# A change to a kernel

A Trainium2 kernel in raw Bass. Each change is traced through the code before it is run; then its result is given, and at the end why.

## The inputs

From the reference program:

~~~python
kernel_name = 'mk_gps_d1_gnn_r32_6f88d7'
~~~

The reference program's inputs, by name, type and shape:

~~~text
x: float32 [625, 256]
src: int32 [20625]
dst: int32 [20625]
edge_attr_64: float32 [20625, 64]
L0_gnn_Wn: float32 [3, 256, 256]
L0_gnn_bn: float32 [3, 256]
L0_gnn_We: float32 [3, 64, 256]
L0_gnn_be: float32 [3, 256]
L0_gnn_Wc: float32 [3, 512, 256]
L0_gnn_bc: float32 [3, 256]
L0_gnn_gamma: float32 [3, 256]
L0_gnn_beta: float32 [3, 256]
L0_mix_t: float32 [4]
L0_mix_w_qkv: float32 [256, 384]
L0_mix_mem_kv: float32 [2, 4, 32, 4]
L0_mix_w_out: float32 [128, 256]
L0_mix_b_out: float32 [256]
L0_mix_g_out: float32 [256]
L0_mix_g_pre: float32 [256]
L0_ffn_w1s: float32 [255, 256]
L0_ffn_b1s: float32 [255]
L0_ffn_w2s: float32 [255, 256, 256]
L0_ffn_b2s: float32 [255, 256]
~~~

## The kernel

This version passes the check below. Parts that the changes do not touch are left out, as marked.

~~~python
import numpy as np
import concourse.bass as bass
from concourse import mybir
from contextlib import ExitStack
F32 = mybir.dt.float32
BF16 = mybir.dt.bfloat16
F16 = mybir.dt.float16
I32 = mybir.dt.int32
ALU = mybir.AluOpType
ACT = mybir.ActivationFunctionType
AX = mybir.AxisListType
N = 625
D = 256
TP = 128
NT = 5
R = NT * TP
LAST = N - 4 * TP
DE = 64
EC = DE + 3
EP = 125
EB = 2 * EP
NB = 83
EG = 6
NG = -(-NB // EG)
HR = 6
ED = 3
WX = 22
JX = WX * NT
BD = 512 // NT
E_TAIL = 6 * 512 + (N - 6 * BD) * NT
NL = 3
H, DH, MEM = 4, 32, 4
HID = H * DH
LEVELS = 8
NODES = 2 ** LEVELS - 1
LEAVES = 2 ** (LEVELS - 1)
WIN = 64
NW = 10
RING = 68
PAIRS = RING // 2
EARLY = 25
NS = 16
HEAD = 8
NLHS = 5
SUM_BANKS = (0, 1, 2, 3, 5, 6)
NSEC = 4
RU = 12
EPS_LN = 1e-5
EPS_NORM = 1e-12
SORTED = range(1, LEVELS)
ORDER = (6, 3, 1, 4, 7, 2, 5)
PLACE = {l: t for t, l in enumerate(ORDER)}
FIXED = {l: [n for n in range(2 ** l) if n < HEAD or n % 2] for l in SORTED}
MOVED = {l: 2 ** l - len(FIXED[l]) for l in SORTED}
UNITS = {l: MOVED[l] + NW - 1 for l in SORTED}
BASE = {l: sum(UNITS[m] for m in ORDER[:PLACE[l]]) for l in SORTED}
BASE2 = {l: sum(len(FIXED[m]) for m in ORDER[:PLACE[l]]) for l in SORTED}
PAIR0 = {l: sum(2 ** (m - 1) for m in ORDER[:PLACE[l]]) for l in SORTED}
U = sum(UNITS.values())
U2 = sum(len(f) for f in FIXED.values())
COLS = {l: slice(BASE[l], BASE[l] + UNITS[l]) for l in SORTED}
HALF = ((0, 512), (512, R))
LG_AT = ((5, 0), (5, NODES), (6, 0), (6, NODES), (7, 0))
B2_AT = tuple([(1, k) for k in range(2, 9)] + [(2, k) for k in range(4, 7)])
UPPER = [(l, k) for l in ORDER for k in range(UNITS[l]) if k < len(FIXED[l]) or (l, k) in B2_AT]
UP = {lk: n for n, lk in enumerate(UPPER)}
UP_FIXED = [UP[l, k] for l in ORDER for k in range(len(FIXED[l]))]
Z2_AT = ((4, 0), (7, 0), (5, 0), (4, D), (7, D))
TOP_V = (NW - 1) * WIN * 1025
TOP_PE = (RING - 1) * 4096 + (NW - 1) * D
class Chain:
    def __init__(self, eng, sem):
        self.eng, self.sem, self.n = eng, sem, 0
    def __call__(self, ins):
        ins.then_inc(self.sem, 1)
        self.n += 1
    def wait(self):
        self.eng.wait_ge(self.sem, self.n)
STEP_E = round(EB * N / ((NB - 0.5) * EB) * 2 ** 13)
SHIFT_E = 16
BASE_E = STEP_E // 2 - (WX - 1) * 2 ** 12 + SHIFT_E * 2 ** 13
def first_column(b):
    return max(0, min(N - WX, (b * STEP_E + BASE_E >> 13) - SHIFT_E))
def pieces(c0, c1, step):
    cuts = [c0] + [c for c in range(step, N, step) if c0 < c < c1] + [c1]
    return list(zip(cuts[:-1], cuts[1:]))
def rows(i):
    return TP if i < NT - 1 else LAST
def graph_layer(nc, x, src, dst, edge, Wn, bn, We, be, Wc, bc, gamma, beta, w_qkv, mem_kv, w_out, b_out, g_out,
                g_pre, w1s, b1s, w2s, b2s, out):
    ctx = ExitStack()
    with ctx:
        def sem(name):
            return ctx.enter_context(nc.semaphore(name))
        def sb(name, shape, dt=F32):
            return ctx.enter_context(nc.sbuf_tensor(name, shape, dt))
        def part(region, at, p, *dims):
            n = int(np.prod(dims))
            names = "abcd"[:len(dims)]
            flat = region[0:p, at:at + n]
            if len(dims) == 1:
                return flat
            return flat.rearrange(f"p ({' '.join(names)}) -> p {' '.join(names)}", **dict(zip(names, dims)))
        def part16(region, at, p, dt, *dims):
            n = int(np.prod(dims))
            names = "abcd"[:len(dims)]
            flat = region[0:p, at:at + n // 2].bitcast(dt)
            if len(dims) == 1:
                return flat
            return flat.rearrange(f"p ({' '.join(names)}) -> p {' '.join(names)}", **dict(zip(names, dims)))
        reg = sb("reg", [128, 25768 + 14232])
        xin = part(reg, 25768 + 12824, 128, NT, D)
# ... lines 113 to 120 left out
        ident = sb("ident", [128, 128])
        ones = sb("ones", [128, 128])
        ones_b = sb("ones_b", [128, 128], BF16)
        zeros_b = sb("zeros_b", [128, 512], BF16)
        below = sb("below", [128, 128], BF16)
        iota = sb("iota", [128, R], F16)
        row0 = sb("row0", [128, 1])
        kk = sb("kk", [128, U])
# ... lines 129 to 133 left out
        w0 = sb("w0", [NB, 2])
# ... lines 135 to 170 left out
        vrow = part(reg_m, 768, 13, D)
        bd = part(reg_m, 1024, HID, HID)
        bhot = part16(reg_q, 0, EP, BF16, HR * EG, 128, 2)
        qkv = part(reg_q, 7680, 128, NT, 3 * HID)
        qT = part(reg_q, 9600, HID, R)
        small = reg_q[:, 10240:11740]
# ... lines 177 to 182 left out
        we = part(reg_r, 21648, DE, NL, D)
# ... lines 184 to 193 left out
        iota2 = part16(reg, 16900, 128, F16, 128, 2)
# ... lines 195 to 205 left out
        AT = part(reg_q, 0, 128, NT, R)
# ... lines 207 to 211 left out
        ET = part(reg_q, 7680, EC, R)
# ... lines 213 to 240 left out
        lhs = part(reg_w, 4672, 128, NLHS, 2, WIN)
# ... lines 242 to 246 left out
        ps = ctx.enter_context(nc.psum_tensor("ps", [128, 8, 512], F32))
        ps_flat = ps[:, :, :].rearrange("p b c -> p (b c)")
        lg_pairs = ps[:, 5:7, 0:2 * NODES].rearrange("p b (t n) -> p b t n", t=2)
        in_x = [sem(f"in_x{i}") for i in range(NT)]
        in_idx, in_vec, in_we, in_bc, in_wq, in_mkv, in_wo, in_w1s, in_late = (
            sem(n) for n in ("in_idx", "in_vec", "in_we", "in_bc", "in_wq", "in_mkv", "in_wo", "in_w1s",
                             "in_late"))
        in_wn = [sem(f"in_wn{l}") for l in range(NL)]
        in_wc = [sem(f"in_wc{l}") for l in range(NL)]
        in_ed = [sem(f"in_ed{b}") for b in range(ED)]
        in_ring = [sem(f"in_ring{b}") for b in range(NS)]
        s_out = sem("stored")
        v_chain, s_chain, g_chain = sem("v_chain"), sem("s_chain"), sem("g_chain")
        x_pad, made = sem("x_pad"), sem("made")
        MADE = {n: i + 1 for i, n in enumerate((
            "ident", "lhs", "ones", "w0", "iota", "iota2", "below", "row0", "kk", "ones_b", "zeros_b", "bd",
            "er_ones", "ids", "row65"))}
        idx_ready, p_idx, idx_T, tabs_e = sem("idx_ready"), sem("p_idx"), sem("idx_T"), sem("tabs_e")
        p_vec, lhs_cols, p_we, s_we = sem("p_vec"), sem("lhs_cols"), sem("p_we"), sem("s_we")
        p_wnT, s_wnT, p_raug, s_raug, p_w12, s_w12 = (sem(n) for n in (
            "p_wnT", "s_wnT", "p_raug", "s_raug", "p_w12", "s_w12"))
        var_r, s_rstd, xn_ready, p_xnT, s_hT, wq_ready = (sem(n) for n in (
            "var_r", "s_rstd", "xn_ready", "p_xnT", "s_hT", "wq_ready"))
        ss_ready, s_nrm, s16_ready, p_qkv, s_qkv = (sem(n) for n in ("ss_ready", "s_nrm", "s16_ready", "p_qkv", "s_qkv"))
        p_att, v_mkv, v_km, v_sub, s_exp = (sem(n) for n in ("p_att", "v_mkv", "v_km", "v_sub", "s_exp"))
        P_ATT = {n: i + 1 for i, n in enumerate(("mkv", "kT", "kmax", "context", "sums", "qT", "values"))}
# ... lines 273 to 279 left out
        AT_V = {b: n + 1 for n, b in enumerate((0, 2, 4, 6))}
        AT_S = {b: n + 1 for n, b in enumerate((1, 3, 5))}
# ... lines 282 to 290 left out
        TABS = {n: i + 1 for i, n in enumerate(("steps", "nodes", "addresses"))}
# ... lines 292 to 296 left out
        def loads_of(p):
            return (in_ring[p % NS], 16 * (p // NS + 1))
        def level_of(p):
            return [l for l in ORDER if PAIR0[l] <= p][-1]
        def last_step(p):
            l = level_of(p)
            if MOVED[l] == 0:
                return BASE[l] + UNITS[l]
            return BASE[l] + max(p - PAIR0[l] + 6, HEAD + 1)
        def blocks(g):
            return range(g * EG, min((g + 1) * EG, NB))
        def registers(ap, engine, top):
            _, values = nc.values_load_multi_w_load_instructions(
                ap, engines=[engine], min_val=0, max_val=top,
                skip_runtime_bounds_check_because="tables of columns that are clamped where they are made")
            return values
        def within(value, top):
            return nc.s_assert_within(value, 0, top,
                                      skip_runtime_bounds_check_because="fields of packed tables, clamped where they are made")
        block = ctx.enter_context(nc.Block())
        def edge_group(e, g):
            to, sem_ = raw[:, g % ED, :].rearrange("p (b c) -> p b c", b=EG), in_ed[g % ED]
            n = len(blocks(g)) - (g == NG - 1)
            frm = edge[g * EG * EB:(g * EG + n) * EB, :].rearrange("(b p c) f -> p b (c f)", p=EP, c=2)
            e.dma_start(to[0:112, 0:n, :], frm[0:112]).then_inc(sem_, 16)
            e.dma_start(to[112:EP, 0:n, :], frm[112:EP]).then_inc(sem_, 16)
            if g == NG - 1:
                last = edge[(NB - 1) * EB:(NB - 1) * EB + EP, :]
                e.dma_start(to[0:63, n, 0:DE], last[0:EP:2]).then_inc(sem_, 16)
                e.dma_start(to[63:EP, n, 0:DE], last[1:EP:2]).then_inc(sem_, 16)
        def raw_loaded(g):
            return (in_ed[g % ED], 32 * (g // ED + 1) + (32 if g == NG - 1 else 0))
        def at_bank(b):
            d0, d1 = b * BD, min((b + 1) * BD, N)
            return (AT[:, :, d0:d1].rearrange("p t d -> p d t"),
                    ps[:, b, 0:(d1 - d0) * NT].rearrange("p (d t) -> p d t", t=NT))
        @block.sync
        def _(e):
            for i in (1, 3):
                e.dma_start(xin[:, i, :], x[i * TP:(i + 1) * TP, :]).then_inc(in_x[i], 16)
            e.dma_start(vrow[12:13, :], g_pre.unsqueeze(0)).then_inc(in_vec, 16)
            for r, v in enumerate((bn, be, gamma, beta)):
                e.dma_start(vrow[3 * r:3 * r + 3, :], v).then_inc(in_vec, 16)
            e.dma_start(we, We.rearrange("l p d -> p l d")).then_inc(in_we, 16)
            ends = ((1, dst), (0, src))
            for j, v in ends:
# ... lines 343 to 374 left out
            def pair(p):
                l = level_of(p)
                n0 = 2 ** l - 1 + 2 * (p - PAIR0[l])
                e.dma_start(ring[:, p % PAIRS, :].rearrange("p (n c) -> p n c", n=2),
                            w2s[n0:n0 + 2].rearrange("n (p k) d -> p n (k d)", p=128)
                            ).then_inc(in_ring[p % NS], 16)
# ... lines 381 to 408 left out
        def _(e):
            c = Chain(e, g_chain)
            e.memset(xin[96:128, NT - 1, :], 0.0).then_inc(x_pad, 1)
            e.wait_ge(x_pad, 1)
            c(e.memset(ident[:, :], 0.0))
            c.wait()
            e.affine_select(out=ident[:, :], in_=ident[:, :], compare_op=ALU.not_equal, fill=1.0, base=0,
                            pattern=[[-1, 128]], channel_multiplier=1).then_inc(made, 1)
            c(e.memset(lhs_e, 0.0))
            e.memset(lhs_n, 0.0).then_inc(made, 1)
            e.memset(ones[:, :], 1.0).then_inc(made, 1)
            e.iota(w0_i[:, 0:1], [[0, 1]], base=BASE_E, channel_multiplier=STEP_E).then_inc(made, 1)
            e.iota(iota[:, :], [[1, R]], base=0, channel_multiplier=0,
                   allow_small_or_imprecise_dtypes=True).then_inc(made, 1)
            e.iota(iota2, [[1, 128], [0, 2]], base=0, channel_multiplier=0,
                   allow_small_or_imprecise_dtypes=True).then_inc(made, 1)
            c(e.memset(below[:, :], 1.0))
            c.wait()
            e.affine_select(out=below[:, :], in_=below[:, :], compare_op=ALU.is_gt, fill=0.0, base=0,
                            pattern=[[1, 128]], channel_multiplier=-1).then_inc(made, 1)
            e.iota(row0[:, :], [[0, 1]], base=0, channel_multiplier=1,
                   allow_small_or_imprecise_dtypes=True).then_inc(made, 1)
            c(e.iota(bound[:, :], [[0, 1]], base=WIN, channel_multiplier=WIN, allow_small_or_imprecise_dtypes=True))
            c(e.iota(twice[:, :], [[0, 1]], base=HEAD, channel_multiplier=2, allow_small_or_imprecise_dtypes=True))
            c(e.memset(Mw[:, :], 0.0))
            for l in SORTED:
                ins = e.iota(kk[:, COLS[l]], [[2, UNITS[l]]], base=HEAD, channel_multiplier=0,
                             allow_small_or_imprecise_dtypes=True)
                if l < LEVELS - 1:
                    c(ins)
                else:
                    ins.then_inc(made, 1)
            e.memset(ones_b[:, :], 1.0).then_inc(made, 1)
            e.memset(zeros_b[:, :], 0.0).then_inc(made, 1)
            c(e.memset(bd, 0.0))
            c.wait()
            for h in range(H):
                ins = e.memset(bd[h * DH:(h + 1) * DH, h * DH:(h + 1) * DH], DH ** -0.5)
                if h < H - 1:
                    c(ins)
                    c.wait()
                else:
                    ins.then_inc(made, 1)
            e.wait_ge(made, MADE["bd"])
            c(e.memset(er[:, 2 * NB - 1, 0:DE], 0.0))
            e.memset(er[:, :, DE:EC], 1.0).then_inc(made, 1)
            c(e.iota(ids[:, :, 0], [[0, NT]], base=0, channel_multiplier=1, allow_small_or_imprecise_dtypes=True))
            c.wait()
            e.iota(ids[:, :, 1], [[TP, NT]], base=0, channel_multiplier=0,
                   allow_small_or_imprecise_dtypes=True).then_inc(made, 1)
            e.tensor_scalar(row65[:, :], row0[:, :], DE + 0.5, None, ALU.is_gt).then_inc(made, 1)
            e.wait_ge(acc_ready, 1)
            c(e.memset(ET[0:DE, N:R], 0.0))
            c.wait()
            e.memset(ET[DE:EC, N:R], 1.0).then_inc(ET_ones, 1)
            e.wait_ge(ET_ones, 1)
            e.wait_ge(edges_end, 1)
# ... lines 466 to 471 left out
            e.affine_select(out=sel, in_=sel, compare_op=ALU.is_ge, fill=0.0, base=2,
                            pattern=[[3, LEVELS], [0, 128]], channel_multiplier=-1).then_inc(pool_tabs, 1)
            c(e.memset(tab_v[:, :], 0))
            c(e.memset(below_f, 1.0))
            c.wait()
            e.affine_select(out=below_f, in_=below_f, compare_op=ALU.is_gt, fill=0.0, base=0,
                            pattern=[[1, 128]], channel_multiplier=-1).then_inc(below_ready, 1)
            for l in SORTED:
                ins = e.memset(first[:, COLS[l]], float(2 * PAIR0[l] % RING))
# ... lines 481 to 526 left out
                e.wait_ge(os_ready, 4 * (j // 2 + 1))
                e.indirect_dma_start(out[:, :], bass.IndirectOffsetOnAxis(token[:, j:j + 1], 0), os_[:, j, :], None,
                                     bounds_check=N - 1, oob_is_err=False, compute_op=ALU.add).then_inc(s_out, 16)
        @block.scalar
        def _(e):
            c = Chain(e, s_chain)
            for i in (0, 2):
                e.dma_start(xin[:, i, :], x[i * TP:(i + 1) * TP, :]).then_inc(in_x[i], 16)
            e.wait_ge(x_pad, 1)
            e.dma_start(xin[0:112, NT - 1, :], x[4 * TP:4 * TP + 112, :]).then_inc(in_x[NT - 1], 16)
            e.dma_start(xin[112:LAST, NT - 1, :], x[4 * TP + 112:N, :]).then_inc(in_x[NT - 1], 16)
            e.dma_start(wq, w_qkv.rearrange("(k p) d -> p k d", p=128)).then_inc(in_wq, 16)
            def features(g):
                if g == 0:
                    e.wait_ge(made, MADE["er_ones"])
                e.wait_ge(*raw_loaded(g))
                n = 2 * len(blocks(g)) - (g == NG - 1)
                e.copy(er[:, 2 * g * EG:2 * g * EG + n, 0:DE],
                       raw[:, g % ED, 0:n * DE].rearrange("p (n f) -> p n f", f=DE)).then_inc(er_ready, 1)
            def wn_T(l):
                e.wait_ge(p_wnT, l + 1)
                e.copy(WnT[:, l % 2, :, :], ps[:, 5, :].rearrange("p (f k) -> p f k", f=2)).then_inc(s_wnT, 1)
            def raug(l):
                e.wait_ge(p_raug, l + 1)
                e.copy(rhs_aug[0:66, l, :], ps[0:66, 6, 0:D]).then_inc(s_raug, 1)
            def w12(l):
                for k in range(2):
                    e.wait_ge(p_w12, 2 * l + k + 1)
                    e.copy(W12[:, k, l, :], ps[:, 4 + 3 * k, :]).then_inc(s_w12, 1)
            def z2_first(i):
                e.wait_ge(l_z2, i + 1)
                e.copy(z2_0[:, i, :], ps[:, Z2_AT[i][0], Z2_AT[i][1]:Z2_AT[i][1] + D]).then_inc(l_z2e, 1)
            e.wait_ge(made, MADE["ones"])
            c(e.activation(small[:, 0:1], ones[:, 0:1], ACT.Sqrt))
            e.wait_ge(var_r, 1)
            e.activation(rstd[:, :], rv[:, 1, :], ACT.Sqrt).then_inc(s_rstd, 1)
            e.wait_ge(ss_ready, 1)
            e.activation(small[:, 16:16 + NT], small[:, 8:8 + NT], ACT.Sqrt).then_inc(s_nrm, 1)
            for i in range(NT):
                e.wait_ge(p_xnT, i + 1)
                e.copy(hT[:, :, i * TP:(i + 1) * TP],
                       ps[:, 2 + i % 2, 0:2 * TP].rearrange("p (k t) -> p k t", k=2)).then_inc(s_hT, 1)
            e.wait_ge(p_we, 1)
            e.copy(lhs_e[:, :, :, 0:DE].rearrange("p f l c -> p l f c"),
                   ps[:, 7, 0:NL * 2 * DE].rearrange("p (l f c) -> p l f c", l=NL, f=2)).then_inc(s_we, 1)
            e.wait_ge(s16_ready, 1)
            for i in range(NT):
                e.wait_ge(p_qkv, i + 1)
                e.activation(qkv[:, i, :], ps[:, i % 2, 0:3 * HID], ACT.Copy,
                             scale=small[:, 24 + i:25 + i]).then_inc(s_qkv, 1)
            wn_T(0)
            e.wait_ge(p_idx, 1)
            e.wait_ge(idx_T, 1)
            c(e.copy(idxT[:, :, :, :].rearrange("p j b q -> p j q b"),
                     ps[0:EP, 2, 0:6 * NB].rearrange("p (j q b) -> p j q b", j=3, q=2)))
            e.wait_ge(tabs_e, 1)
# ... lines 583 to 588 left out
            e.wait_ge(v_sub, 1)
            e.activation(qkv[:, :, 0:HID], qkv[:, :, 0:HID], ACT.Exp).then_inc(s_exp, 1)
            e.wait_ge(v_sub, 2)
            e.activation(small[0:MEM, 200:200 + HID], small[0:MEM, 200:200 + HID], ACT.Exp).then_inc(s_exp, 1)
            e.wait_ge(v_sub, 3)
            e.activation(qkv[:, :, HID:2 * HID], qkv[:, :, HID:2 * HID], ACT.Exp).then_inc(s_exp, 1)
            features(1)
            w12(1)
# ... lines 597 to 611 left out
            for i in range(NT):
                e.wait_ge(v_mo, i + 1)
                e.activation(sq[:, i, :], acc[:, i, :], ACT.Square,
                             accum_out=small[:, 740 + i:741 + i]).then_inc(s_sq, 1)
            e.wait_ge(s_sq, NT)
            e.activation(small[:, 740:740 + NT], small[:, 740:740 + NT], ACT.Sqrt).then_inc(s_sq, 1)
            for g in range(5, NG):
                features(g)
# ... lines 620 to 622 left out
            def at_part(b):
                at_to, at_frm = at_bank(b)
                e.copy(at_to, at_frm).then_inc(at_ready_s, 1)
            def c_part(n):
                c0, c1 = HALF[n]
                e.wait_ge(p_c, n + 1)
                e.copy(c_row[:, c0:c1], ps[:, 7, 0:c1 - c0]).then_inc(c_ready, 1)
# ... lines 630 to 639 left out
                def relu(i):
                    e.wait_ge(l_t, l * NT + i + 1)
                    for k in range(2):
                        ins = e.activation(hT[:, k, i * TP:(i + 1) * TP], ps[:, 5 + i % 3, k * TP:(k + 1) * TP], ACT.Relu,
                                           bias=vecT[:, k, 9 + l:10 + l], scale=vecT[:, k, 6 + l:7 + l])
                        if k == 0:
                            c(ins)
                        else:
                            ins.then_inc(l_hT, 1)
# ... lines 649 to 656 left out
            def cut(q, n, frm):
                i0, i1 = (0, NT - 1, NT)[n:n + 2]
                e.copy(xp[:, q, i0:i1, :], frm[:, i0:i1, :]).then_inc(x_cut, 1)
            e.wait_ge(l_r, NL * NT + 1)
            e.activation(rstd[:, 0:NT - 1], rv[:, 1, 0:NT - 1], ACT.Sqrt).then_inc(l_sq, 1)
            def x_T(i):
                e.wait_ge(p_xnT, NT + i + 1)
                e.copy(hT[:, :, i * TP:(i + 1) * TP],
                       ps[:, i, 0:2 * TP].rearrange("p (k t) -> p k t", k=2)).then_inc(s_hT, 1)
# ... lines 666 to 689 left out
            for i in range(NT):
                e.activation(root[:, i, :], ps[:, i, D:2 * D], ACT.Copy, scale=gw[:, i, 0:1]).then_inc(s_root, 1)
            def sorted_tokens(m):
                k, (c0, c1) = m // 2, HALF[m % 2]
                e.wait_ge(p_sort, m + 1)
                e.copy(xsT[:, k, c0:c1], ps[:, m, 0:c1 - c0]).then_inc(s_sort, 1)
# ... lines 696 to 727 left out
        def _(e):
            c = Chain(e, v_chain)
            for i in range(NT):
                e.wait_ge(in_x[i], 16 if i < NT - 1 else 32)
                c(e.bn_stats(stats[:, i, :], xin[:, i, :]))
            c.wait()
# ... lines 734 to 737 left out
            c.wait()
            e.reciprocal(rv[:, 1, :], rv[:, 0, :]).then_inc(var_r, 1)
            e.wait_ge(var_r, 1)
            e.scalar_tensor_tensor(out=small[:, 8:8 + NT], in0=mv[:, :, 1], scalar=float(D), in1=rv[:, 1, :],
                                   op0=ALU.mult, op1=ALU.mult).then_inc(ss_ready, 1)
            e.wait_ge(s_rstd, 1)
            for i in range(NT):
                e.tensor_scalar(acc[:, i, :], xin[:, i, :], mv[:, i, 0:1], rstd[:, i:i + 1], ALU.subtract,
                                ALU.mult).then_inc(xn_ready, 1)
            e.wait_ge(p_vec, 1)
            c(e.tensor_copy(vecT[:, :, :], ps[:, 6, 0:26].rearrange("p (k v) -> p k v", k=2)))
            e.wait_ge(in_wq, 16)
            c.wait()
            for k in range(2):
                e.tensor_scalar(wq[:, k, :], wq[:, k, :], vecT[:, k, 12:13], None, ALU.mult).then_inc(wq_ready, 1)
            e.wait_ge(made, MADE["lhs"])
            c(e.tensor_tensor(lhs_e[:, :, :, DE:DE + 1].rearrange("p k l o -> p k (l o)"), vecT[:, :, 0:3], vecT[:, :, 3:6],
                              ALU.add))
            e.tensor_copy(lhs_n[:, :, :, DE + 1:DE + 2].rearrange("p k l o -> p k (l o)"),
                          vecT[:, :, 0:3]).then_inc(lhs_cols, 1)
            e.wait_ge(s_nrm, 1)
            c(e.tensor_scalar(small[:, 16:16 + NT], small[:, 16:16 + NT], EPS_NORM, float(1.0 / np.sqrt(D)), ALU.max,
                              ALU.mult))
            c.wait()
            e.reciprocal(small[:, 24:24 + NT], small[:, 16:16 + NT]).then_inc(s16_ready, 1)
            e.wait_ge(made, MADE["w0"])
            c(e.tensor_scalar(w0_i[:, 1:2], w0_i[:, 0:1], 13, None, ALU.logical_shift_right))
            e.wait_ge(in_idx, 128)
            c(e.tensor_copy(dst_f, idxi[:, 1, :]))
            c(e.tensor_scalar(src_hi, idxi[:, 0, :], 7, None, ALU.logical_shift_right))
            c.wait()
# ... lines 769 to 787 left out
            e.wait_ge(xn_ready, NT)
            e.tensor_tensor(xin[:, :, :], xin[:, :, :], acc[:, :, :], ALU.add).then_inc(v_xx, 1)
            e.wait_ge(p_idx, 1)
            e.tensor_copy(idxH[:, :, :, :].rearrange("p j b q -> p j q b"),
                          ps[0:EP, 2, 0:6 * NB].rearrange("p (j q b) -> p j q b", j=3, q=2)).then_inc(idx_T, 1)
            c(e.tensor_reduce(out=anyf[:, :], in_=ps[0:1, 3, 0:NB], axis=AX.X, op=ALU.max))
            c.wait()
            e.tensor_copy(tab_any[:, :], anyf[:, :]).then_inc(tabs_e, 1)
            def edge_hots(g):
                if g == 0:
                    e.wait_ge(idx_T, 1)
                    e.wait_ge(made, MADE["iota2"])
                if g >= HR:
                    e.wait_ge(edge_done, g - HR + 1)
                b, n = g * EG, len(blocks(g))
                s0 = g % HR * EG
                def pairs(to, w, j):
                    e_keys = idxH[:, j, b:b + n, :].unsqueeze(2).broadcast_to([EP, n, w, 2])
                    return e.tensor_tensor(to, iota2[0:EP, 0:w, :].unsqueeze(1).broadcast_to([EP, n, w, 2]), e_keys,
                                           ALU.is_equal)
                pairs(jhot[:, s0:s0 + n, :, :], JX, 1)
                keys = idxH[:, 2, b:b + n, :].rearrange("p b q -> p (b q)")
                e.tensor_tensor(dhot[:, 2 * s0:2 * (s0 + n), :], iota[0:EP, 0:WX].unsqueeze(1).broadcast_to([EP, 2 * n, WX]),
                                keys.unsqueeze(2).broadcast_to([EP, 2 * n, WX]), ALU.is_equal)
                ins = pairs(bhot[:, s0:s0 + n, :, :], 128, 0)
                ins.then_inc(hots, 1)
# ... lines 814 to 826 left out
            c.wait()
            e.tensor_scalar(small[:, 40:168], ident[:, :], km[:, 3:4], None, ALU.mult).then_inc(v_km, 1)
            qv = qkv[:, :, 0:HID].rearrange("p t (h d) -> p t h d", h=H)
            qs = small[:, 176:176 + NT * H]
            qs4 = qs.rearrange("p (t h) -> p t h", t=NT)
            qb = qs4.unsqueeze(3).broadcast_to([128, NT, H, DH])
            e.wait_ge(s_qkv, NT)
            c(e.tensor_reduce(out=qs4, in_=qv, axis=AX.X, op=ALU.max))
            c.wait()
# ... lines 836 to 850 left out
            edge_hots(3)
            e.wait_ge(made, MADE["bd"])
            e.wait_ge(p_att, P_ATT["sums"])
            e.tensor_tensor(small[:, 340:340 + HID], ps[:, 0, 0:HID], bd, ALU.mult).then_inc(v_ctx, 1)
            e.reciprocal(small[:, 330:331], ps[:, 1, 0:1]).then_inc(v_ctx, 1)
            edge_hots(4)
            e.wait_ge(p_att, P_ATT["values"])
            e.wait_ge(v_ctx, 2)
            e.tensor_scalar(small[:, 480:480 + D], ps[:, 2, 0:D], small[:, 330:331], None, ALU.mult).then_inc(v_cw, 1)
            e.wait_ge(in_wo, 48)
            e.wait_ge(v_xx, 1)
# ... lines 862 to 875 left out
            c.wait()
            e.tensor_tensor(acc[:, :, :], acc[:, :, :], xin[:, :, :], ALU.add).then_inc(acc_ready, 1)
            for g in range(HR, NG):
                edge_hots(g)
# ... lines 880 to 915 left out
            def at_part(b):
                at_to, at_frm = at_bank(b)
                e.tensor_copy(at_to, at_frm).then_inc(at_ready, 1)
            at_part(0)
            c.wait()
            e.wait_ge(E_main, 1)
            e.wait_ge(made, MADE["row65"])
            e.tensor_scalar(ET[DE:EC, 0:N], ET[DE:EC, 0:N], row65[DE:EC, :], None, ALU.max).then_inc(E_ready, 1)
            for b in (2, 4, 6):
                at_part(b)
            def times_share(l, i):
                if l > 0:
                    e.wait_ge(l_hT, (l - 1) * NT + i + 1)
                tile = slice(i * TP, (i + 1) * TP)
                e.tensor_tensor(hTc[:, :, tile], hT[:, :, tile], c_row[:, tile].unsqueeze(1).broadcast_to([128, 2, TP]),
                                ALU.mult).then_inc(hc_ready, 1)
# ... lines 932 to 956 left out
            def tile_end(i):
                e.wait_ge(g_y, i + 1)
                e.scalar_tensor_tensor(out=acc[:, i, :], in0=y[:, i, :], scalar=0.0, in1=acc[:, i, :], op0=ALU.max,
                                       op1=ALU.add).then_inc(x1_ready, 1)
                e.wait_ge(x1_ready, i + 1)
                c(e.bn_stats(stats[:, i, :], acc[:, i, :]))
# ... lines 963 to 969 left out
            def norm_end(i0, i1):
                c.wait()
                for i in range(i0, i1):
                    c(e.bn_aggr(mv[:, i, :], stats[:, i, :]))
                c.wait()
                c(e.tensor_scalar(rv[:, 0, i0:i1], mv[:, i0:i1, 1], EPS_LN, None, ALU.add))
                c.wait()
                e.reciprocal(rv[:, 1, i0:i1], rv[:, 0, i0:i1]).then_inc(l_r, 1)
                e.wait_ge(l_sq, NL * NT + (1 if i0 == 0 else 2))
                for i in range(i0, i1):
                    e.tensor_scalar(xf[:, i, :], acc[:, i, :], mv[:, i, 0:1], rstd[:, i:i + 1], ALU.subtract,
                                    ALU.mult).then_inc(xn_ready, 1)
# ... lines 982 to 1018 left out
            for i in range(NT):
                e.tensor_scalar(Pm[:, i, :], iota[:, :], rank[:, i:i + 1], None, ALU.is_equal).then_inc(v_Pm, 1)
            e.wait_ge(p_pre, 1)
            c(e.tensor_scalar(Gw, ps[0:NW - 1, 7, 128:128 + LEAVES], bound[0:NW - 1, :], None, ALU.is_lt))
            e.tensor_scalar(pre_i, ps[0:1, 7, 128:128 + LEAVES], float(R - 1), None, ALU.min).then_inc(v_pre, 1)
            e.wait_ge(g_gw, 1)
            for l in range(1, LEVELS):
# ... lines 1026 to 1033 left out
            e.tensor_tensor(colp[:, :, :, 2], colr[:, :, :], colp[:, :, :, 1], ALU.subtract).then_inc(colp_ready, 1)
            e.wait_ge(made, MADE["kk"])
            e.wait_ge(pool_tabs, 2)
            e.wait_ge(v_pre, 1)
# ... lines 1038 to 1085 left out
            def level_rows(t, n):
                c0, c1 = HALF[n]
                if n == 0:
                    if t > 1:
                        e.wait_ge(lhs_full, BASE[ORDER[t - 1]])
                        e.wait_ge(lhs2_full, BASE2[ORDER[t - 1]])
                    c(e.tensor_scalar(nrow[:, t % 2 * R:(t % 2 + 1) * R], nleaf, LEVELS - 1 - ORDER[t], None,
                                      ALU.logical_shift_right))
                e.wait_ge(p_spread, 2 * t + n + 3)
                e.tensor_tensor(xs[t % 2][:, :, c0:c1], xsT[:, :, c0:c1],
                                ps[:, 5 + n if t == 0 else 7, 0:c1 - c0].unsqueeze(1).broadcast_to([128, 2, c1 - c0]),
                                ALU.mult).then_inc(spread_read, 1)
            def masked(to, t, off, node):
                nodes = nrow[:, t % 2 * R:(t % 2 + 1) * R]
                return e.scalar_tensor_tensor(out=to, in0=nodes[:, bass.ds(off, WIN)].unsqueeze(1).broadcast_to([128, 2, WIN]),
                                              scalar=node, in1=xs[t % 2][:, :, bass.ds(off, WIN)], op0=ALU.is_equal,
                                              op1=ALU.mult)
# ... lines 1103 to 1142 left out
        def _(e):
            def mm(to, lhsT, rhs, start, stop):
                return e.matmul(to, lhsT, rhs, start=start, stop=stop, skip_group_check=True)
            def tr(to, frm, k):
                return e.transpose(to, frm, ident[0:k, 0:k])
            def keep_busy(bank, n):
                for _ in range(n):
                    mm(ps[:, bank, :], zeros_b[:, 0:128], zeros_b[:, :], False, False)
            e.wait_ge(made, MADE["ident"])
            e.wait_ge(in_vec, 80)
            for k in range(2):
                ins = tr(ps[:, 6, k * 13:(k + 1) * 13], vrow[:, k * 128:(k + 1) * 128], 13)
            ins.then_inc(p_vec, 1)
            def wn_T(l):
                e.wait_ge(in_wn[l], 16)
                if l > 0:
                    e.wait_ge(s_wnT, l)
                for f in range(2):
                    for k in range(2):
                        ins = tr(ps[:, 5, f * 256 + k * 128:f * 256 + (k + 1) * 128], wn[:, k, l, f * 128:(f + 1) * 128], 128)
                ins.then_inc(p_wnT, 1)
# ... lines 1164 to 1176 left out
            def w12(l):
                e.wait_ge(s_wnT, l + 1)
                for k in range(2):
                    if l == 0:
                        e.wait_ge(s_we, 1)
                    else:
                        e.wait_ge(s_w12, 2 * l + k - 1)
                    for half in range(2):
                        for f in range(2):
                            ins = mm(ps[:, 4 + 3 * k, half * D:(half + 1) * D], WnT[:, l % 2, f, k * 128:(k + 1) * 128],
                                     wc[:, 2 * half + f, l, :], f == 0, f == 1)
                    ins.then_inc(p_w12, 1)
            for i in range(NT):
                e.wait_ge(xn_ready, i + 1)
                if i >= 2:
                    e.wait_ge(s_hT, i - 1)
                for k in range(2):
                    ins = tr(ps[:, 2 + i % 2, k * TP:(k + 1) * TP], acc[:, i, k * 128:(k + 1) * 128], 128)
                ins.then_inc(p_xnT, 1)
            e.wait_ge(in_we, 16)
            for l in range(NL):
                for f in range(2):
                    ins = tr(ps[:, 7, (l * 2 + f) * DE:(l * 2 + f + 1) * DE], we[:, l, f * 128:(f + 1) * 128], DE)
            ins.then_inc(p_we, 1)
            e.wait_ge(wq_ready, 2)
            for i in range(NT):
                e.wait_ge(s_hT, i + 1)
                if i >= 2:
                    e.wait_ge(s_qkv, i - 1)
                for k in range(2):
                    ins = mm(ps[:, i % 2, 0:3 * HID], hT[:, k, i * TP:(i + 1) * TP], wq[:, k, :], k == 0, k == 1)
                ins.then_inc(p_qkv, 1)
            wn_T(0)
            e.wait_ge(idx_ready, 1)
            for j in range(3):
                for q in range(2):
                    tr(ps[0:EP, 2, (j * 2 + q) * NB:(j * 2 + q + 1) * NB], idxf[:, j, q::2], NB)
            tr(ps[0:1, 3, 0:NB], tw[:, 2:3], NB)
            tr(ps[0:EP, 3, 2 * NB:3 * NB], w0[:, 1:2].broadcast_to([NB, EP]), NB).then_inc(p_idx, 1)
            raug(0)
            w12(0)
# ... lines 1218 to 1223 left out
            for i in range(NT):
                e.wait_ge(s_qkv, i + 1)
                to = ps[:, 2, i * TP:(i + 1) * TP] if i < 4 else ps[:, 3, 0:LAST]
                if i == 4:
# ... lines 1228 to 1232 left out
            e.wait_ge(v_km, 1)
            mm(ps[:, 3, 384:384 + HID], ones[:, :], small[:, 40:168], True, True).then_inc(p_att, 1)
            wn_T(2)
            raug(2)
# ... lines 1237 to 1244 left out
            for i in range(NT):
                n = rows(i)
                mm(ps[:, 0, 0:HID], qkv[0:n, i, 2 * HID:], qkv[0:n, i, HID:2 * HID], i == 0, False)
            mm(ps[:, 0, 0:HID], mkvT[:, 1, :], small[0:MEM, 200:200 + HID], False, True).then_inc(p_att, 1)
            for i in range(NT):
                n = rows(i)
                mm(ps[:, 1, 0:1], qkv[0:n, i, HID:2 * HID], ones[0:n, 0:1], i == 0, False)
            mm(ps[:, 1, 0:1], small[0:MEM, 200:200 + HID], ones[0:MEM, 0:1], False, True).then_inc(p_att, 1)
            e.wait_ge(v_q, 1)
            e.wait_ge(s_raug, NL)
# ... lines 1255 to 1259 left out
            e.wait_ge(in_wo, 48)
            mm(ps[:, 2, 0:D], small[:, 340:340 + HID], wo, True, True).then_inc(p_att, 1)
            def z2_first(i):
                b, o = Z2_AT[i]
                if i >= 3:
                    e.wait_ge(l_z2e, i - 2)
                for k in range(2):
                    ins = mm(ps[:, b, o:o + D], hT[:, k, i * TP:(i + 1) * TP], W12[:, k, 0, D:2 * D], k == 0, k == 1)
                ins.then_inc(l_z2, 1)
# ... lines 1269 to 1274 left out
            for i in range(NT):
                if i >= 2:
                    e.wait_ge(v_mo, i - 1)
                mm(ps[:, i % 2, 0:D], qT[:, i * TP:(i + 1) * TP], small[:, 480:480 + D], True, True).then_inc(p_mo, 1)
            for i in range(3, NT):
                z2_first(i)
            e.wait_ge(made, MADE["zeros_b"])
            for b in (2, 3, 6, 5, 4, 7, 1, 0):
                if b in (5, 4, 7):
# ... lines 1284 to 1303 left out
            with e.If(again > 0):
                e.sem_inc(w_done, 1)
                with e.Fori(0, NB) as g:
                    for q in range(2):
# ... lines 1308 to 1313 left out
                        mm(ps_flat[0:EC, E_TAIL:E_TAIL + N - 512], wide_e, wide_d[:, 512:N], False,
                           False).then_inc(w_done, 1)
            mm(ps_flat[:, 511:512], zeros_b[:, 0:128], zeros_b[:, 0:1], False, False).then_inc(edges_end, 1)
            def h_w2(l, tiles):
                for i in tiles:
                    e.wait_ge(l_hT, (l - 1) * NT + i + 1)
                    for k in range(2):
                        ins = mm(ps[:, i, 0:D], hT[:, k, i * TP:(i + 1) * TP], W12[:, k, l, D:2 * D], k == 0, k == 1)
                    ins.then_inc(l_z2, 1)
            def own(l, i):
                e.wait_ge(hc_ready, l * NT + i + 1)
                for k in range(2):
                    mm(ps[:, i, 0:D], hTc[:, k, i * TP:(i + 1) * TP], W12[:, k, l, 0:D], l > 0 and k == 0, False)
                return mm(ps[:, i, 0:D], ET[:, i * TP:(i + 1) * TP], rhs_aug[:, l, :], False, l == 0)
            def around(l, i):
                for j in range(NT):
                    ins = mm(ps[:, i, 0:D], AT[:, j, i * TP:(i + 1) * TP], (z2 if l else z2_0)[:, j, :], l == 0 and j == 0,
                             l > 0 and j == NT - 1)
                return ins
            def back(l, i):
                e.wait_ge(l_xh, l * NT + i + 1)
                if i >= 3:
                    e.wait_ge(l_hT, l * NT + i - 2)
                for k in range(2):
                    ins = tr(ps[:, 5 + i % 3, k * TP:(k + 1) * TP], xhat[:, i, k * 128:(k + 1) * 128], 128)
                ins.then_inc(l_t, 1)
            def share_row(n):
                c0, c1 = HALF[n]
                return mm(ps[:, 7, 0:c1 - c0], row65[DE:DE + 2, 0:1].broadcast_to([2, 128]), ET[DE:DE + 2, c0:c1], True, True)
# ... lines 1343 to 1383 left out
            def x_T(i):
                e.wait_ge(xn_ready, NT + i + 1)
                for k in range(2):
                    ins = tr(ps[:, i, k * TP:(k + 1) * TP], xf[:, i, k * 128:(k + 1) * 128], 128)
                ins.then_inc(p_xnT, 1)
            def logits(i):
                b, o = LG_AT[i]
                e.wait_ge(s_hT, NT + i + 1)
                for k in range(2):
                    ins = mm(ps[:, b, o:o + NODES], hT[:, k, i * TP:(i + 1) * TP], w1T[:, k, 0:NODES], False, k == 1)
                ins.then_inc(p_lg, 1)
# ... lines 1395 to 1407 left out
            keep_busy(4, 8)
            mm(ps[:, 4, 0:D], zeros_b[:, 0:128], zeros_b[:, 0:D], False, False).then_inc(p_root, 1)
            e.wait_ge(made, MADE["zeros_b"])
            e.wait_ge(s_abs, 1)
            keep_busy(7, 2)
# ... lines 1413 to 1426 left out
            mm(ps[:, 5, :].rearrange("p (t n) -> p t n", t=4), counts, below_f.unsqueeze(1).broadcast_to([128, 4, LEAVES]),
               False, True)
            mm(ps[:, 6, 0:LEAVES], counts, below_f, False, True).then_inc(p_rk, 1)
            mm(ps[0:NW - 1, 7, 128:128 + LEAVES], count[:, 0:1].broadcast_to([128, NW - 1]), below_f, True, True
               ).then_inc(p_pre, 1)
            def sort_tokens(k, i):
                e.wait_ge(v_Pm, i + 1)
                for q in range(3):
                    for n, (c0, c1) in enumerate(HALF):
                        ins = mm(ps[:, 2 * k + n, 0:c1 - c0], xp[:, q, i, k::2], Pm[:, i, c0:c1],
                                 q == 0 and i == 0, q == 2 and i == NT - 1)
                if i == NT - 1:
                    ins.then_inc(p_sort, 2)
# ... lines 1440 to 1451 left out
            def spread(t, n):
                c0, c1 = HALF[n]
                if t > 0:
                    e.wait_ge(spread_read, 2 * t + n + 2)
                if t == 1:
                    e.wait_ge(s_gwT, NT)
                mm(ps[:, (4, 7)[n] if t < 0 else 5 + n if t == 0 else 7, 0:c1 - c0], sel[:, ORDER[t] if t >= 0 else 0, :],
                   leaf_rows[:, c0:c1], True, True).then_inc(p_spread, 1)
            for i in range(1, NT):
                sort_tokens(1, i)
# ... lines 1462 to 1536 left out
_INS = ["x", "src", "dst", "edge_attr_64", "L0_gnn_Wn", "L0_gnn_bn", "L0_gnn_We", "L0_gnn_be", "L0_gnn_Wc", "L0_gnn_bc",
        "L0_gnn_gamma", "L0_gnn_beta", "L0_mix_w_qkv", "L0_mix_mem_kv", "L0_mix_w_out", "L0_mix_b_out",
        "L0_mix_g_out", "L0_mix_g_pre", "L0_ffn_w1s", "L0_ffn_b1s", "L0_ffn_w2s", "L0_ffn_b2s"]
def kernel(**inputs):
# ... lines 1541 to 1546 left out
    for name in _INS:
        a = _np.ascontiguousarray(inputs[name])
        arrays[f"in_{name}_dram"] = a
        args.append(nc.dram_tensor(f"in_{name}_dram", a.shape, _mybir.dt.from_np(a.dtype), kind="ExternalInput").ap())
    out = nc.dram_tensor("out_0_dram", (N, D), F32, kind="ExternalOutput").ap()
# ... lines 1552 to 1555 left out
~~~

## The check

Each version is built for the chip and then run in the instruction-level simulator with its race detector on. The run must end, and the outputs must be finite and agree with the reference within bounds. A version can fail by a data race, a semaphore race, a deadlock, NaN or inf, wrong values, a read of memory that it has not written, or a refusal by the build. The simulator fills memory that was never written with NaN and refuses most reads of bytes that still belong to an earlier tile.

## Change 1, to the kernel above

~~~diff
--- before.py
+++ after.py
@@ -259,7 +259,7 @@
         v_chain, s_chain, g_chain = sem("v_chain"), sem("s_chain"), sem("g_chain")
         x_pad, made = sem("x_pad"), sem("made")
         MADE = {n: i + 1 for i, n in enumerate((
-            "ident", "lhs", "ones", "w0", "iota", "iota2", "below", "row0", "kk", "ones_b", "zeros_b", "bd",
+            "ident", "zeros_b", "ones", "lhs", "w0", "iota2", "iota", "below", "row0", "kk", "ones_b", "bd",
             "er_ones", "ids", "row65"))}
         idx_ready, p_idx, idx_T, tabs_e = sem("idx_ready"), sem("p_idx"), sem("idx_T"), sem("tabs_e")
         p_vec, lhs_cols, p_we, s_we = sem("p_vec"), sem("lhs_cols"), sem("p_we"), sem("s_we")
@@ -332,7 +332,7 @@
                     ps[:, b, 0:(d1 - d0) * NT].rearrange("p (d t) -> p d t", t=NT))
         @block.sync
         def _(e):
-            for i in (1, 3):
+            for i in (1, 2, 3):
                 e.dma_start(xin[:, i, :], x[i * TP:(i + 1) * TP, :]).then_inc(in_x[i], 16)
             e.dma_start(vrow[12:13, :], g_pre.unsqueeze(0)).then_inc(in_vec, 16)
             for r, v in enumerate((bn, be, gamma, beta)):
@@ -414,14 +414,16 @@
             c.wait()
             e.affine_select(out=ident[:, :], in_=ident[:, :], compare_op=ALU.not_equal, fill=1.0, base=0,
                             pattern=[[-1, 128]], channel_multiplier=1).then_inc(made, 1)
+            e.memset(zeros_b[:, :], 0.0).then_inc(made, 1)
+            e.memset(ones[:, :], 1.0).then_inc(made, 1)
             c(e.memset(lhs_e, 0.0))
             e.memset(lhs_n, 0.0).then_inc(made, 1)
-            e.memset(ones[:, :], 1.0).then_inc(made, 1)
             e.iota(w0_i[:, 0:1], [[0, 1]], base=BASE_E, channel_multiplier=STEP_E).then_inc(made, 1)
+            e.iota(iota2, [[1, 128], [0, 2]], base=0, channel_multiplier=0,
+                   allow_small_or_imprecise_dtypes=True).then_inc(made, 1)
             e.iota(iota[:, :], [[1, R]], base=0, channel_multiplier=0,
                    allow_small_or_imprecise_dtypes=True).then_inc(made, 1)
-            e.iota(iota2, [[1, 128], [0, 2]], base=0, channel_multiplier=0,
-                   allow_small_or_imprecise_dtypes=True).then_inc(made, 1)
+            e.wait_ge(wq_ready, 2)
             c(e.memset(below[:, :], 1.0))
             c.wait()
             e.affine_select(out=below[:, :], in_=below[:, :], compare_op=ALU.is_gt, fill=0.0, base=0,
@@ -439,7 +441,6 @@
                 else:
                     ins.then_inc(made, 1)
             e.memset(ones_b[:, :], 1.0).then_inc(made, 1)
-            e.memset(zeros_b[:, :], 0.0).then_inc(made, 1)
             c(e.memset(bd, 0.0))
             c.wait()
             for h in range(H):
@@ -530,8 +531,7 @@
         @block.scalar
         def _(e):
             c = Chain(e, s_chain)
-            for i in (0, 2):
-                e.dma_start(xin[:, i, :], x[i * TP:(i + 1) * TP, :]).then_inc(in_x[i], 16)
+            e.dma_start(xin[:, 0, :], x[0:TP, :]).then_inc(in_x[0], 16)
             e.wait_ge(x_pad, 1)
             e.dma_start(xin[0:112, NT - 1, :], x[4 * TP:4 * TP + 112, :]).then_inc(in_x[NT - 1], 16)
             e.dma_start(xin[112:LAST, NT - 1, :], x[4 * TP + 112:N, :]).then_inc(in_x[NT - 1], 16)
@@ -562,18 +562,26 @@
             e.activation(rstd[:, :], rv[:, 1, :], ACT.Sqrt).then_inc(s_rstd, 1)
             e.wait_ge(ss_ready, 1)
             e.activation(small[:, 16:16 + NT], small[:, 8:8 + NT], ACT.Sqrt).then_inc(s_nrm, 1)
-            for i in range(NT):
+            def token_T(i):
                 e.wait_ge(p_xnT, i + 1)
                 e.copy(hT[:, :, i * TP:(i + 1) * TP],
                        ps[:, 2 + i % 2, 0:2 * TP].rearrange("p (k t) -> p k t", k=2)).then_inc(s_hT, 1)
+            def attend(i):
+                e.wait_ge(p_qkv, i + 1)
+                e.activation(qkv[:, i, :], ps[:, i % 2, 0:3 * HID], ACT.Copy,
+                             scale=small[:, 24 + i:25 + i]).then_inc(s_qkv, 1)
+            token_T(0)
+            token_T(1)
+            token_T(2)
+            token_T(3)
+            e.wait_ge(s16_ready, 1)
+            attend(0)
+            token_T(4)
+            for i in range(1, NT):
+                attend(i)
             e.wait_ge(p_we, 1)
             e.copy(lhs_e[:, :, :, 0:DE].rearrange("p f l c -> p l f c"),
                    ps[:, 7, 0:NL * 2 * DE].rearrange("p (l f c) -> p l f c", l=NL, f=2)).then_inc(s_we, 1)
-            e.wait_ge(s16_ready, 1)
-            for i in range(NT):
-                e.wait_ge(p_qkv, i + 1)
-                e.activation(qkv[:, i, :], ps[:, i % 2, 0:3 * HID], ACT.Copy,
-                             scale=small[:, 24 + i:25 + i]).then_inc(s_qkv, 1)
             wn_T(0)
             e.wait_ge(p_idx, 1)
             e.wait_ge(idx_T, 1)
@@ -741,25 +749,30 @@
             e.scalar_tensor_tensor(out=small[:, 8:8 + NT], in0=mv[:, :, 1], scalar=float(D), in1=rv[:, 1, :],
                                    op0=ALU.mult, op1=ALU.mult).then_inc(ss_ready, 1)
             e.wait_ge(s_rstd, 1)
-            for i in range(NT):
+            def normal(i):
                 e.tensor_scalar(acc[:, i, :], xin[:, i, :], mv[:, i, 0:1], rstd[:, i:i + 1], ALU.subtract,
                                 ALU.mult).then_inc(xn_ready, 1)
+            normal(0)
+            normal(1)
+            normal(2)
+            e.wait_ge(s_nrm, 1)
+            c(e.tensor_scalar(small[:, 16:16 + NT], small[:, 16:16 + NT], EPS_NORM, float(1.0 / np.sqrt(D)), ALU.max,
+                              ALU.mult))
+            c.wait()
+            e.reciprocal(small[:, 24:24 + NT], small[:, 16:16 + NT]).then_inc(s16_ready, 1)
             e.wait_ge(p_vec, 1)
             c(e.tensor_copy(vecT[:, :, :], ps[:, 6, 0:26].rearrange("p (k v) -> p k v", k=2)))
             e.wait_ge(in_wq, 16)
             c.wait()
             for k in range(2):
                 e.tensor_scalar(wq[:, k, :], wq[:, k, :], vecT[:, k, 12:13], None, ALU.mult).then_inc(wq_ready, 1)
+            normal(3)
+            normal(4)
             e.wait_ge(made, MADE["lhs"])
             c(e.tensor_tensor(lhs_e[:, :, :, DE:DE + 1].rearrange("p k l o -> p k (l o)"), vecT[:, :, 0:3], vecT[:, :, 3:6],
                               ALU.add))
             e.tensor_copy(lhs_n[:, :, :, DE + 1:DE + 2].rearrange("p k l o -> p k (l o)"),
                           vecT[:, :, 0:3]).then_inc(lhs_cols, 1)
-            e.wait_ge(s_nrm, 1)
-            c(e.tensor_scalar(small[:, 16:16 + NT], small[:, 16:16 + NT], EPS_NORM, float(1.0 / np.sqrt(D)), ALU.max,
-                              ALU.mult))
-            c.wait()
-            e.reciprocal(small[:, 24:24 + NT], small[:, 16:16 + NT]).then_inc(s16_ready, 1)
             e.wait_ge(made, MADE["w0"])
             c(e.tensor_scalar(w0_i[:, 1:2], w0_i[:, 0:1], 13, None, ALU.logical_shift_right))
             e.wait_ge(in_idx, 128)
@@ -796,7 +809,7 @@
             def edge_hots(g):
                 if g == 0:
                     e.wait_ge(idx_T, 1)
-                    e.wait_ge(made, MADE["iota2"])
+                    e.wait_ge(made, MADE["iota"])
                 if g >= HR:
                     e.wait_ge(edge_done, g - HR + 1)
                 b, n = g * EG, len(blocks(g))
@@ -1148,11 +1161,9 @@
             def keep_busy(bank, n):
                 for _ in range(n):
                     mm(ps[:, bank, :], zeros_b[:, 0:128], zeros_b[:, :], False, False)
-            e.wait_ge(made, MADE["ident"])
-            e.wait_ge(in_vec, 80)
-            for k in range(2):
-                ins = tr(ps[:, 6, k * 13:(k + 1) * 13], vrow[:, k * 128:(k + 1) * 128], 13)
-            ins.then_inc(p_vec, 1)
+            e.wait_ge(made, MADE["zeros_b"])
+            for _ in range(11):
+                mm(ps[:, 4, :], zeros_b[:, 0:128], zeros_b[:, :], True, True)
             def wn_T(l):
                 e.wait_ge(in_wn[l], 16)
                 if l > 0:
@@ -1186,26 +1197,39 @@
                             ins = mm(ps[:, 4 + 3 * k, half * D:(half + 1) * D], WnT[:, l % 2, f, k * 128:(k + 1) * 128],
                                      wc[:, 2 * half + f, l, :], f == 0, f == 1)
                     ins.then_inc(p_w12, 1)
-            for i in range(NT):
+            def token_T(i):
                 e.wait_ge(xn_ready, i + 1)
                 if i >= 2:
                     e.wait_ge(s_hT, i - 1)
                 for k in range(2):
                     ins = tr(ps[:, 2 + i % 2, k * TP:(k + 1) * TP], acc[:, i, k * 128:(k + 1) * 128], 128)
                 ins.then_inc(p_xnT, 1)
-            e.wait_ge(in_we, 16)
-            for l in range(NL):
-                for f in range(2):
-                    ins = tr(ps[:, 7, (l * 2 + f) * DE:(l * 2 + f + 1) * DE], we[:, l, f * 128:(f + 1) * 128], DE)
-            ins.then_inc(p_we, 1)
-            e.wait_ge(wq_ready, 2)
-            for i in range(NT):
+            def attend(i):
                 e.wait_ge(s_hT, i + 1)
                 if i >= 2:
                     e.wait_ge(s_qkv, i - 1)
                 for k in range(2):
                     ins = mm(ps[:, i % 2, 0:3 * HID], hT[:, k, i * TP:(i + 1) * TP], wq[:, k, :], k == 0, k == 1)
                 ins.then_inc(p_qkv, 1)
+            token_T(0)
+            e.wait_ge(in_vec, 80)
+            for k in range(2):
+                ins = tr(ps[:, 6, k * 13:(k + 1) * 13], vrow[:, k * 128:(k + 1) * 128], 13)
+            ins.then_inc(p_vec, 1)
+            token_T(1)
+            token_T(2)
+            e.wait_ge(wq_ready, 2)
+            attend(0)
+            token_T(3)
+            attend(1)
+            token_T(4)
+            for i in range(2, NT):
+                attend(i)
+            e.wait_ge(in_we, 16)
+            for l in range(NL):
+                for f in range(2):
+                    ins = tr(ps[:, 7, (l * 2 + f) * DE:(l * 2 + f + 1) * DE], we[:, l, f * 128:(f + 1) * 128], DE)
+            ins.then_inc(p_we, 1)
             wn_T(0)
             e.wait_ge(idx_ready, 1)
             for j in range(3):
~~~

### Trace

1. The hunks in order.
 - `MADE`: the order becomes ident 1, zeros_b 2, ones 3, lhs 4, w0 5, iota2 6, iota 7, below 8, row0 9, kk 10, ones_b 11, bd 12, er_ones 13, ids 14, row65 15.
 - Sync: also loads `xin[:, 2, :]`, with `in_x[2]`.
 - GpSimd: memsets of `zeros_b` and `ones` move ahead of `lhs_e`/`lhs_n`; `iota2` and `iota` swap; `e.wait_ge(wq_ready, 2)` is added before `below`; the old `zeros_b` memset goes.
 - ScalarE: drops the tile 2 load. Copies from banks 2/3 to `hT` and from banks 0/1 to `qkv` are interleaved, and the `p_we` copy moves behind them.
 - VectorE: `normal(0..2)`, then `s16_ready`, `vecT`, `wq`, `normal(3..4)`, then the `lhs` wait.
 - `edge_hots` waits for `MADE["iota"]`.
 - TensorE: waits for `MADE["zeros_b"]`, then 11 matmuls into bank 4. `p_vec` follows `token_T(0)`, attends are interleaved, and the `we` transposes into bank 7 come last.

2. Does the increment order match the table? GpSimd increments `made` at ident, zeros_b, ones, lhs_n, w0_i, iota2, iota, below, row0, the last kk, ones_b, the last bd, er, ids, row65. That is 15 increments in the table's order. The names match.

3. Loads. `in_x[2]` gets 16 once, now from sync, and VectorE waits for 16. `in_vec` still gets 5 x 16 = 80. Tile 4 keeps its `x_pad` wait and its 32. Nothing changes there except the issuing queue.

4. Can the new interleaving deadlock? TensorE's `token_T(0)` needs `xn_ready` 1. `p_vec` then lets VectorE past `wait_ge(p_vec, 1)`, which sits after `normal(2)`. `token_T(2)` needs `xn_ready` 3 and `s_hT` 1, both available. `wq_ready` 2 needs `p_vec` and `in_wq`, whose DMA ScalarE issues before its first compute.
 - Middle trip: `attend(0)` needs `s_hT` 1; `token_T(3)` needs `xn_ready` 4 (`normal(3)`, after the `wq` products) and `s_hT` 2. ScalarE's `token_T(3)` meets `p_xnT` 4, then `s16_ready`, then `p_qkv` 1.
 - Last trips: TensorE `token_T(4)` needs `s_hT` 3; `attend(2)` needs `s_qkv` 1; `attend(3)` needs `s_hT` 4 and `s_qkv` 2; `attend(4)` needs 5 and 3. ScalarE gives `s_qkv` 2 after its `token_T(4)`, whose `p_xnT` 5 TensorE issued before `attend(2)`.
 No cycle appears.

5. Does GpSimd's new wait close a cycle? Before it, GpSimd has given `made` 7. On the path to `wq_ready` 2, TensorE needs `made` 2, ScalarE needs 3, and VectorE waits for `MADE["lhs"]` only after `wq_ready`. The loads of `vrow` are issued before sync's unprinted lines. The path does not need `made` 8.

6. PSUM. The 11 matmuls use `True, True` on bank 4, with bf16 operands from `zeros_b`, ordered by `made` 2. The next printed writer of bank 4 is `w12(0)`, also TensorE and with `f == 0` as start, so the zeros do not carry over. Bank 6 holds the `vrow` transposes and is read once by VectorE under `p_vec`. Banks 2/3 are reused for the indices only after `attend(4)` has seen `s_hT` 5. For bank 7, `w12(0)` waits for `s_we` 1 at k=0, before its k=1 writes. All these bank handovers have waits.

7. VectorE scalars. `s_nrm` precedes the in-place product on `small[:, 16:21]`, `c.wait()` precedes the reciprocal, and `s16_ready` guards ScalarE's scale read. `vecT` is written under `c`, and `c.wait()` precedes its read. These moved reads have their producers.

8. The meaning of `MADE["zeros_b"]` falls from 11 to 2, so later TensorE reads of `ones_b` and `below` lose that cover. VectorE waits for `MADE["bd"]` = 12 before `v_ctx`, and the attention result passes through that to TensorE's later work. The exact TensorE wait is in unprinted lines, so no finding rests here. `edge_hots` now waits for 7, covering `iota2` at 6 and `iota` at 7. `ident` is covered by TensorE's wait for 2.

9. Another wait whose meaning moved is the one on `ones`: before, `MADE["ones"]` was 3 and `lhs` was 2, so ScalarE's `e.wait_ge(made, MADE["ones"])` also covered the lhs memsets. Now ones is 3 and lhs is 4. What does ScalarE write in lhs? After the attends:
 `e.copy(lhs_e[:, :, :, 0:DE]..., ps[:, 7, ...]).then_inc(s_we, 1)`.
 GpSimd writes the same bytes with `c(e.memset(lhs_e, 0.0))`, issued after the increment to 3. Its chain increment goes to `g_chain`, and the first increment behind it that reaches other engines is the one to 4, on `lhs_n`.

10. Can another path order the copy after that memset? ScalarE's waits up to the copy are `made` 3, `var_r`, `ss_ready`, `p_xnT` 1..5, `s16_ready`, `p_qkv` 1..5 and `p_we` 1.
 - TensorE behind `p_we`: `made` 2, `xn_ready` up to 5, `in_vec`, `wq_ready` 2, `s_hT`, `s_qkv`, `in_we`. None needs `made` 4.
 - VectorE behind `xn_ready` 5, `wq_ready` 2 and `s16_ready`: `in_x`, its own chain, `var_r`, `s_rstd`, `s_nrm`, `p_vec`, `in_wq`. Its `e.wait_ge(made, MADE["lhs"])` stands after `normal(4)`, so no signal ScalarE or TensorE consumed carries it. Four statistics lines before `var_r` are left out; the printed code around them is the bn_stats, variance and reciprocal sequence.
 - `in_x[4]` is behind `x_pad`, which precedes the memset.
 - GpSimd's `wq_ready` wait points the other way and stands after the memset.
 The Trainium skill's architecture overview says that engines run in parallel and synchronise only through semaphores, and calls unsynced access to the same memory a real hazard. The write by ScalarE and the memset by GpSimd have no ordering edge.

11. Would timing hide it? The memset is early and the copy late, so values would very likely be right: the weights land last. The check's race detector, however, looks for accesses that nothing orders. VectorE's own write of `lhs_e[..., DE:DE+1]` stays behind `made` 4 and is clean.

12. Weighing: no cycle, bank conflict or missing data was found. The fault is a write-after-write pair on `lhs_e[:, :, :, 0:DE]`, GpSimd memset against ScalarE copy, caused by moving `ones` ahead of `lhs` while the ScalarE wait stayed at ones. It is present on every schedule as a missing edge. The forecast is a data race report; what remains for a pass is an unprinted ordering wait or a detector that goes by actual times only.

Verdict before the run: it fails with a data race (chance of passing: 12 in 100).

### Result

The version failed with a data race.

~~~text
RaceCondition: Single-core race (core 0)
WRITE(reg) without proper synchronization with prior op WRITE(reg) which is Pool instruction #11, but this WRITE is only synchronized with Pool instructions through #10.
Prior Instruction I-490 :  PL Memset out=[dt.float32@reg_set+24976:[[40000, 128], [1, 396]]] mode=Const constant=0  update:S[g_chain]++1
Current Instruction I-2951 : ACT TensorCopy wait:S[p_we]>=1 out=[dt.float32@reg_set+24976:[[40000, 128], [66, 3], [198, 2], [1, 64]]] in=[dt.float32@ps_set+3584:[[4096, 128], [1, 384]]]  update:S[s_we]++1
~~~

## Why change 1 failed

Another version passed the same check. Against the failing version:

~~~diff
--- before.py
+++ after.py
@@ -579,6 +579,7 @@
             token_T(4)
             for i in range(1, NT):
                 attend(i)
+            e.wait_ge(made, MADE["lhs"])
             e.wait_ge(p_we, 1)
             e.copy(lhs_e[:, :, :, 0:DE].rearrange("p f l c -> p l f c"),
                    ps[:, 7, 0:NL * 2 * DE].rearrange("p (l f c) -> p l f c", l=NL, f=2)).then_inc(s_we, 1)
~~~

The message pairs GpSimd's `c(e.memset(lhs_e, 0.0))` (I-490, 396 elements, `update:S[g_chain]++1`) with ScalarE's copy from bank 7 (3584 = 7 * 512) into `lhs_e[:, :, :, 0:DE]` (I-2951), which covers 384 of those elements per partition.

In the passing kernel both lhs memsets preceded `ones`. ScalarE's first wait on `made`, `e.wait_ge(made, MADE["ones"])` at 3, therefore also covered `lhs` at 2. Change 1 puts `zeros_b` and `ones` ahead of the lhs memsets, so `ones` is still 3 while `lhs` is 4. ScalarE is then ordered only through the `ones` memset, likely the message's Pool #10, the one just before #11. VectorE's wait for `lhs` stands after `normal(4)`, so nothing behind `p_we` carries it either.

The repair adds `e.wait_ge(made, MADE["lhs"])` before the copy. It is a cure: value 4 comes with completion of the `lhs_n` memset. By the Trainium skill's GPSIMD reference, that completion joins all eight cores, each of which takes instructions in order.

The deciding rule is in the code and the message; the skill's architecture overview adds that unsynchronised access is a real hazard. On a chip (not run), a late memset would zero weights already copied, though the long path to the copy makes that unlikely.

The trace in hindsight. The forecast was right. Steps 9 and 10 decided it: step 9 saw `ones` stay 3 while `lhs` went from 2 to 4, and step 10 searched ScalarE's, TensorE's and VectorE's waits for another route to the memset. No step's conclusion is false here; step 10's list of ScalarE's waits leaves out its `e.wait_ge(x_pad, 1)`, which orders nothing after the `xin` memset and so changes nothing. The result settles step 12's two doubts: no unprinted wait ordered the pair, and the detector does not go by actual times. Step 8 rested on left-out TensorE lines for `ones_b` and `below`; step 5's view of sync and step 10's view of the four statistics lines before `var_r` were also partly unprinted. The next version's pass, with the one added wait, supports steps 5 and 8 for the simulator; the race report itself shows that the four statistics lines of step 10 carried no ordering for the pair.

To carry over. When producers that share one counting semaphore are reordered, list for every existing wait the buffers its old value covered besides the named one, and check that each consumer on that engine still has an edge to them, including writers that overwrite a memset.
